# A change to a kernel

A Trainium2 kernel in raw Bass. Each change is traced through the code before it is run; then its result is given, and at the end why.

## The inputs

The reference program's inputs, by name, type and shape:

~~~text
L0_attn_x: float32 [8, 512, 128]
L0_attn_qkv_w: float32 [384, 128]
L0_attn_out_w: float32 [128, 128]
L0_attn_hex_w: float32 [6, 128]
L0_attn_hamming_lambda_logit: float32 []
L0_attn_q6_w: float32 [6, 128]
L0_attn_transforms: float32 [7, 6, 6]
L0_attn_transform_weights: float32 [16, 7]
L0_attn_scale_logit: float32 []
L0_attn_sips_alpha: float32 [1]
L0_attn_sips_beta: float32 [1]
L0_ffn_W_r: float32 [128, 128]
L0_ffn_W_k: float32 [128, 128]
L0_ffn_W_v: float32 [128, 128]
L0_ffn_mu_r: float32 [128]
L0_ffn_mu_k: float32 [128]
~~~

## The kernel

This version passes the check below. Parts that the changes do not touch are left out, as marked.

~~~python
from contextlib import ExitStack
import concourse.bass as bass
from concourse import mybir
from concourse.alu_op_type import AluOpType as ALU
ACT = mybir.ActivationFunctionType
# ... lines 6 to 25 stand in the diff
PAIRS = QUADS * PAIRS_PER_QUAD
LAST_OF_GROUP = [1, 1, 3, 3, 4]
PAIR_BUFFERS = 10
PSUM_PAIRS = 3
# ... lines 30 to 39 stand in the diff
    for t in range(PAIRS):
        uses += PREP_UNITS.get(t, []) if prep else []
        uses += POST_UNITS.get(t, []) if post else []
    return uses
class Side:
    def __init__(self, batches):
        self.last = batches - 1
        self.prologue = ["xT", "q", "k", "F", "G", "v"]
        self.first = period_uses(False, True)
# ... lines 49 to 64 left out
    def through(self, b, use):
        act = use in ACT_UNITS
        uses = self.uses(b)
        return self.start(b, act) + self.of(uses[:uses.index(use) + 1], act)
# ... lines 69 to 75 left out
        last = (self.uses(b - 1) if isinstance(b, int) else self.steady)[-1]
        assert last not in ACT_UNITS
        return False, self.start(b, False)
def build(nc, x, qkv_w, out_w, hex_w, lam_logit, q6_w, transforms, transform_weights, scale_logit,
          alpha, beta, w_r, w_k, w_v, mu_r, mu_k, out):
    B, T, D = x.shape
    H, NT = transform_weights.shape
    NB = hex_w.shape[0]
# ... lines 84 to 94 stand in the diff
        def sb(name, shape, dt=F32):
            return ctx.enter_context(nc.sbuf_tensor(name, shape, dt))
        def sem(name):
            return ctx.enter_context(nc.semaphore(name))
        raw = ctx.enter_context(nc.psum_tensor("raw", [P, PSUM_PAIRS, 1024], F32))
        side_bank = ctx.enter_context(nc.psum_tensor("side_bank", [P, 512], F32))
        sums = ctx.enter_context(nc.psum_tensor("sums", [P, 512], F32))
        ident = sb("ident", [P, P])
# ... lines 103 to 110 left out
        lat_map = sb("lat_map", [P, P])
        scal = sb("scal", [P, 4])
        tanhs = sb("tanhs", [P, 2])
        cols = sb("cols", [P, 8])
        mu = sb("mu", [P, 2])
        mu_prev = sb("mu_prev", [P, 2])
        tr_sb = sb("tr_sb", [NT, NB * NB])
        tw = sb("tw", [H, NT])
        tw_max = sb("tw_max", [H, 1])
        tw_exp = sb("tw_exp", [H, NT])
# ... lines 121 to 147 stand in the diff
        attnT = sb("attnT", [P, T])
        res = sb("res", [P, JB, D])
# ... lines 150 to 155 left out
        x1T = sb("x1T", [P, 1 + T])
        gated = sb("gated", [P, JB, D])
# ... lines 158 to 169 stand in the diff
        s_pool0 = sem("pool_setup")
        s_tanhs, s_twexp = sem("logit_tanhs"), sem("tw_exp_made")
# ... lines 172 to 178 stand in the diff
        scores_done = sem("scores_done")
        exp_done = sem("exp_done")
        mask_done = sem("mask_done")
        pv_done = sem("pv_done")
        sums_read = sem("sums_read")
        dve_unit = sem("dve_unit")
        act_unit = sem("act_unit")
# ... lines 186 to 198 stand in the diff
        bn_done, aggr_done = sem("bn_done"), sem("aggr_done")
        eps_done, rstd_done = sem("eps_done"), sem("rstd_done")
        centred = sem("centred")
        norm_done = sem("norm_done")
# ... lines 203 to 220 left out
        def pair_units(t):
            quad, p = divmod(t, PAIRS_PER_QUAD)
            if p < 2:
# ... lines 224 to 230 stand in the diff
        def pair_probs(t):
            return probs[:, t % PAIR_BUFFERS]
        def lagged(b, t, lag):
            return (b, t - lag) if t >= lag else (b - 1, t - lag + PAIRS)
        def stand_alone(eng):
            eng.sem_inc(passed, 1)
        @block.sync
        def _(sp):
# ... lines 239 to 340 stand in the diff
                if post:
                    store(b - 1)
            def store(n):
                sp.wait_ge(norm_done, 2 * (n + 1))
                stand_alone(sp)
# ... lines 346 to 352 stand in the diff
                period(i + 1, 0, True, True)
            period(B - 1, 1, True, False)
            for half, (_, bs, _) in enumerate(HALVES):
# ... lines 356 to 358 left out
        @block.tensor
# ... lines 360 to 402 stand in the diff
                pe.wait_ge(mask_done, PAIRS * b + last_of_group(t) + 1)
                if t == 0:
                    pe.wait_ge(dve_freed, side_units.through(b - 1, "v"))
                if t == PAIRS // 2 or (t == 0 and not (isinstance(b, int) and b == 0)):
# ... lines 407 to 417 stand in the diff
                              values[par][:, jb, 4 * quad + r, :], rhs, start=(s == 0 and p == 0),
                              stop=(s == 1 and p == PAIRS_PER_QUAD - 1), skip_group_check=True)
# ... lines 420 to 424 left out
            def four_transposes(o, src):
# ... lines 426 to 432 stand in the diff
                if use == "F" and isinstance(b, int) and b < 0:
                    pe.wait_ge(dve_freed, side_units.through(b, "xT"))
                elif before:
                    pe.wait_ge(act_freed if before[0] else dve_freed, before[1])
                done = act_unit if use in ACT_UNITS else dve_unit
# ... lines 438 to 443 left out
                elif use == "F":
                    last = mm(o, w_fT[:], xT[:])
                elif use == "v":
# ... lines 447 to 453 stand in the diff
                    last = four_transposes(o, lambda n: sums_sb[:, k, n * P:(n + 1) * P])
                elif use == "aT":
                    pe.wait_ge(dve_freed, side_units.through(b, "oT1"))
# ... lines 457 to 476 left out
            def values_of(b, par, step):
                for t in range(PAIRS):
                    if VALUES_STEPS[t] == step:
# ... lines 480 to 502 stand in the diff
                return last
# ... lines 504 to 510 stand in the diff
                side(-1, use)
            pe.wait_ge(s_dve0, DVE0_TW)
# ... lines 513 to 525 stand in the diff
            pe.wait_ge(s_zero, 2)
            transposed(raw[:, 2], [wo_perm] + [w_nat[:, n, :] for n in (4, 5, 6)]).then_inc(s_wT, 1)
# ... lines 528 to 578 left out
        def _(act):
            def tanh(b, t):
                act.wait_ge(raw_ready, PAIRS * b + t + 1)
                if not (isinstance(b, int) and b == 0 and t < PAIR_BUFFERS):
                    act.wait_ge(pv_done, PAIRS * b + last_of_group(t) - PAIR_BUFFERS + 1)
                nc.scalar.activation(pair_probs(t), raw[:, t % PSUM_PAIRS, :].rearrange("p (u i) -> p u i", u=2),
                                     ACT.Tanh).then_inc(tanh_done, 1)
# ... lines 586 to 600 stand in the diff
                    ins = nc.scalar.activation(r_tanh[:].rearrange("p n c -> p (n c)"), o, ACT.Tanh, scale=0.5)
                ins.then_inc(act_freed, 1)
# ... lines 603 to 612 stand in the diff
                    act.dma_start(x_nat[:], x[b + 1].rearrange("(n p) c -> p n c", p=P)).then_inc(x_in, 16)
                for t in range(PAIRS):
# ... lines 615 to 621 stand in the diff
            nc.scalar.activation(tw_exp[:], tw[:], ACT.Exp, bias=tw_max[:], scale=1.0 / TEMP,
# ... lines 623 to 630 stand in the diff
                period(i + 1, 0, True, True)
# ... lines 632 to 651 left out
        def _(pool):
# ... lines 653 to 663 left out
            def mask(b, t):
# ... lines 665 to 669 left out
                pool.wait_ge(exp_done, PAIRS * b + t + 1)
                stand_alone(pool)
                for v in blocks:
# ... lines 673 to 686 stand in the diff
                stand_alone(pool)
                nc.gpsimd.tensor_scalar(var_eps[:], mean_var[:, :, 1], LN_EPS, None, ALU.add).then_inc(eps_done, 1)
                pool.wait_ge(eps_done, m + 1)
                nc.gpsimd.tensor_tensor(rstd[:], var_eps[:], minus_half[:], ALU.pow).then_inc(rstd_done, 1)
            def norm(n, which):
# ... lines 692 to 696 left out
                nc.gpsimd.tensor_tensor(dst[:], dst[:], rstd[:].unsqueeze(2).broadcast_to([P, JB, D]),
                                        ALU.mult).then_inc(norm_done, 1)
# ... lines 699 to 718 stand in the diff
                period(i + 1, 0, True, True)
# ... lines 720 to 733 left out
        def _(dve):
            made = [0]
            def link(ins):
                made[0] += 1
                ins.then_inc(s_dve0, 1)
                dve.wait_ge(s_dve0, made[0])
            def mark(value):
                assert made[0] == value, (made[0], value)
# ... lines 742 to 749 left out
            def unit(b, use):
                dve.wait_ge(dve_unit, side_units.through(b, use))
                return side_place(b, use)
            def x_out(n):
                v.tensor_copy(xT[:], unit(n - 1, "xT")).then_inc(dve_freed, 1)
# ... lines 755 to 778 stand in the diff
                    dve.wait_ge(s_pool0, 3 + 4)
                else:
                    dve.wait_ge(pv_done, PAIRS * (n - 1))
                for s in range(2):
                    dst = values[parity[0]][:].rearrange("p j (k s r) m -> p (j k) s r m", k=2, s=2)
                    src = o.rearrange("p (j s r d) -> p j s r d", s=2, r=4, d=HD)
# ... lines 785 to 791 stand in the diff
            def normalise(n, k):
                o = unit(n + 1, f"oT{k}").rearrange("p (n q m) -> p n q m", n=JB, m=NP)
                v.reciprocal(den_inv[:, k], o[:, :, :, HD]).then_inc(den_done, 1)
# ... lines 795 to 817 left out
            def x1_out(n):
                v.tensor_copy(x1T[:, 1:1 + T], unit(n + 1, "x1T")).then_inc(dve_freed, 1)
            def gate(n):
                o = unit(n + 1, "kv").rearrange("p (n c) -> p n c", n=JB)
# ... lines 822 to 830 stand in the diff
            def period(b, par, post, prep):
                parity[0] = 1 - par
                for t in range(PAIRS):
# ... lines 834 to 837 left out
                    if t >= BIAS_LAG or post:
                        main(*lagged(b, t, BIAS_LAG))
                    for stage, *a in PREP.get(t, []) if prep else []:
# ... lines 841 to 870 stand in the diff
            dve.wait_ge(s_small, 16 * 5)
            link(v.tensor_reduce(tw_sum[:], tw[:], AX.X, ALU.max))
# ... lines 873 to 926 stand in the diff
            for k in range(2):
                for s in range(2):
                    src = w_nat[:, 3, :].rearrange("p (k s r d) -> p k s r d", k=2, s=2, r=4)[:, k, s]
# ... lines 930 to 935 left out
            for n, w in enumerate((w_r_mix, w_k_mix)):
                src = raw[:, 2, (n + 1) * P:(n + 2) * P]
# ... lines 938 to 1020 left out
~~~

## The check

Each version is built for the chip and then run in the instruction-level simulator with its race detector on. The run must end, and the outputs must be finite and agree with the reference within bounds. A version can fail by a data race, a semaphore race, a deadlock, NaN or inf, wrong values, a read of memory that it has not written, or a refusal by the build. The simulator fills memory that was never written with NaN and refuses most reads of bytes that still belong to an earlier tile. The race detector takes semaphore waits and drains, with what follows from them, as order. Queue order serves between TensorE's matmuls and transposes, except in the row-tile case below; on another engine it does not order a compute instruction's write after an earlier compute instruction's read, whatever the distance. It also counts as data races, when nothing orders them, two engines on one PSUM bank and 32-partition quadrant, reads included; two matmuls from different row tiles of one tiling mode into one bank and quadrant; and two Pool instructions in which different Q7 cores both read or both write the same 16 partitions, the cores being counted from each operand's start partition. A wait on an engine's compute instruction covers its earlier compute instructions. Most reads of SBUF or PSUM bytes last written under another tensor's name are refused, padding included.

## Change 1, to the kernel above

~~~diff
--- before.py
+++ after.py
@@ -6,20 +6,19 @@
 AX = mybir.AxisListType
 F32 = mybir.dt.float32
 BF16 = mybir.dt.bfloat16
-DVE0_ONES = 1
-DVE0_BETA = 6
-DVE0_WEIGHTS = 10
-DVE0_TWMAX = 12
-DVE0_TW = 17
-DVE0_TWT = 18
-DVE0_LATTICE = 19
-DVE0_ABS = 20
-DVE0_SHIFT = 30
-DVE0_END = 37
+DVE0_BETA = 7
+DVE0_WEIGHTS = 11
+DVE0_TWMAX = 13
+DVE0_TW = 18
+DVE0_TWT = 19
+DVE0_LATTICE = 20
+DVE0_ABS = 22
+DVE0_SHIFT = 27
+DVE0_END = 34
 P = 128
-LEVELS = 3
 LN_EPS = 1e-5
 SAFE_SCORE = 75.0
+ROW_OF_ONES = 30.0
 TEMP = 0.5
 QUADS = 4
 PAIRS_PER_QUAD = 5
@@ -30,10 +29,9 @@
 BIAS_LAG = 1
 EXP_LAG = 3
 VALUES_STEPS = [6, 7, 7, 9, 11, 11, 12, 13, 14, 15, 16, 18, 19, 19, 19, 20, 20, 24, 25, 25]
-Q, K, J, G = range(4)
+Q, K, G = range(3)
 PREP_UNITS = {0: ["xT"], 1: ["F"], 2: ["q"], 3: ["G"], 5: ["k"], 6: ["v"]}
 POST_UNITS = {4: ["oT0"], 7: ["oT1"], 9: ["aT"], 11: ["y"], 14: ["x1T"], 16: ["kk"], 17: ["rr"], 18: ["kv"]}
-AHEAD_FIRST = [2, 3, 4, 7, 9, 18]
 ACT_UNITS = {"F", "kk", "rr"}
 def period_uses(post, prep):
     uses = []
@@ -84,11 +82,12 @@
     HD = D // H
     JB = T // P
     assert D == P and H == 4 * QUADS and JB == 4 and B % 2 == 0
-    QK_ROWS = LEVELS * LEVELS * HD
-    LAT_ROWS = LEVELS * LEVELS * NB
-    SHIFT_ROW = 2 * LAT_ROWS
-    BIAS_ROWS = SHIFT_ROW + LEVELS
-    HEX_J, HEX_I = 32, 96
+    GROUPS = H // 2
+    FEATS = 2 * NB
+    BIAS = FEATS + 1
+    ROW = 32
+    AT_J = 2 * ROW
+    LAT = NB * H
     NP = HD * 2
     side_units = Side(B)
     with ExitStack() as ctx:
@@ -121,27 +120,19 @@
         tw_sum = sb("tw_sum", [H, 1])
         tw_inv = sb("tw_inv", [H, 1])
         twT = sb("twT", [NT, H])
-        lat_abs = sb("lat_abs", [NB, H])
-        shift_col = sb("shift_col", [P, LEVELS, 1], BF16)
-        shift_f = sb("shift_f", [P, 2])
+        lat_abs = sb("lat_abs", [P, H])
         minus_half = sb("minus_half", [P, JB])
-        q_stack = [sb(f"q_stack{n}", [QK_ROWS, H * T], BF16) for n in range(2)]
-        k_stack = [sb(f"k_stack{n}", [QK_ROWS, H * T], BF16) for n in range(2)]
-        i_stack = [sb(f"i_stack{n}", [BIAS_ROWS, H * T], BF16) for n in range(2)]
-        j_stack = [sb(f"j_stack{n}", [BIAS_ROWS, T], BF16) for n in range(2)]
+        i_side = [sb(f"i_side{n}", [P, GROUPS * T]) for n in range(2)]
+        j_side = [sb(f"j_side{n}", [P, GROUPS * T]) for n in range(2)]
         values = [sb(f"values{n}", [P, JB, H, 32]) for n in range(2)]
         probs = sb("probs", [P, PAIR_BUFFERS, 2, T])
         w_nat = probs[:, 9].rearrange("p u (n c) -> p (u n) c", c=P)
         wo_perm = probs[:, 8, 0, 0:P]
         ones = probs[:, 8, 1, :]
-        ones_rows = probs[0:H, 7].rearrange("p u i -> p (u i)").bitcast(BF16)[:, 0:LEVELS * T]
-        shift_row = probs[0:1, 6].rearrange("p u i -> p (u i)").bitcast(BF16)[:, 0:LEVELS * T] \
-            .rearrange("p (l i) -> p l i", l=LEVELS)
+        shift_row = probs[0:1, 6, 0, 0:T]
         x_nat = sb("x_nat", [P, JB, D])
         xT = sb("xT", [P, T])
-        feats = sb("feats", [P, T])
-        whole = sb("whole", [P, 4, T])
-        parts = sb("parts", [P, 4, LEVELS, T], BF16)
+        whole = sb("whole", [P, 3, T])
         x_res = sb("x_res", [P, JB, D])
         sums_sb = sb("sums_sb", [P, 2, T])
         den_inv = sb("den_inv", [P, 2, JB, H // 2])
@@ -158,12 +149,6 @@
         k_act = sb("k_act", [P, T])
         r_tanh = sb("r_tanh", [P, JB, D])
         final = sb("final", [P, JB, D])
-        q_rows = nc.dram_tensor("q_rows", [LEVELS, LEVELS, P, T], BF16, kind="Internal").ap()
-        k_rows = nc.dram_tensor("k_rows", [LEVELS, LEVELS, P, T], BF16, kind="Internal").ap()
-        j_rows = nc.dram_tensor("j_rows", [LEVELS, P, T], BF16, kind="Internal").ap()
-        lattice_i = nc.dram_tensor("lattice_i", [LEVELS, LEVELS, NB * H, T], BF16, kind="Internal").ap()
-        hamming_i = nc.dram_tensor("hamming_i", [LEVELS, LEVELS, NB, T], BF16, kind="Internal").ap()
-        ones_dram = nc.dram_tensor("ones_dram", [H, LEVELS * T], BF16, kind="Internal").ap()
         s_w, s_wf, s_w_late = sem("w_in"), sem("feature_w_in"), sem("late_w_in")
         s_beta, s_small, s_ident, s_zero = sem("beta_in"), sem("small_in"), sem("ident_made"), sem("zeroed")
         s_wT = sem("w_transposed")
@@ -172,7 +157,7 @@
         s_dve0 = sem("dve_setup")
         s_twT, s_lat, s_bound = sem("tw_transposed"), sem("lattice_product"), sem("bound_product")
         s_consts = sem("consts_made")
-        s_ones_d, s_const_rows = sem("ones_in_dram"), sem("const_rows_in")
+        s_const_rows = sem("const_rows_in")
         raw_ready = sem("raw_ready")
         tanh_done = sem("tanh_done")
         bias_ready = sem("bias_ready")
@@ -186,13 +171,8 @@
         dve_freed = sem("dve_freed")
         act_freed = sem("act_freed")
         x_in = sem("x_in")
-        hi_done, mid_done = [sem(f"hi_done{n}") for n in range(4)], [sem(f"mid_done{n}") for n in range(4)]
-        rest_done, lo_done = [sem(f"rest_done{n}") for n in range(4)], [sem(f"lo_done{n}") for n in range(4)]
-        SCR_DMAS = [LEVELS, LEVELS, 1, 2 * LEVELS]
-        scr_in = [sem(f"scratch_in{n}") for n in range(4)]
-        STACK_DMAS = [1, 1, 2, 2]
-        stack_in = [sem(f"stack_in{n}") for n in range(4)]
-        first_qk, first_g, second_in = sem("first_qk_in"), sem("first_g_in"), sem("second_in")
+        LOADS = [2, 2, 4]
+        loaded = [sem(f"{name}_rows_in") for name in ("q", "k", "bias")]
         xres_in = sem("xres_in")
         den_done, attn_done = sem("den_done"), sem("attn_done")
         res_done = sem("res_done")
@@ -224,7 +204,7 @@
                 return [[(4 * quad + r, 0, 0, T)] for r in (2 * p, 2 * p + 1)]
             if p < 4:
                 return [[(4 * quad + r, 1, 0, 3 * P), (4 * quad + r, 3, 3 * P, P)] for r in (2 * p - 4, 2 * p - 3)]
-            return [[(4 * quad + r, 2, (r % 2) * 2 * P, 2 * P) for r in (2 * u, 2 * u + 1)] for u in range(2)]
+            return [[(4 * quad + r, 2, (r // 2) * 2 * P, 2 * P) for r in (u, u + 2)] for u in range(2)]
         def last_of_group(t):
             quad, p = divmod(t, PAIRS_PER_QUAD)
             return quad * PAIRS_PER_QUAD + LAST_OF_GROUP[p]
@@ -239,102 +219,61 @@
             sp.dma_start(x_nat[:], x[0].rearrange("(n p) c -> p n c", p=P)).then_inc(x_in, 16)
             sp.dma_start(w_nat[:, 0:3, :], qkv_w.rearrange("(t p) c -> p t c", p=P)).then_inc(s_w, 16)
             sp.wait_ge(s_zero, 1)
-            for at, w in ((0, q6_w), (HEX_J, hex_w)):
-                sp.dma_start(w_nat[at:at + LEVELS * NB, 7, :],
-                             w.unsqueeze(0).broadcast_to([LEVELS, NB, D])).then_inc(s_wf, 16)
-            sp.dma_start(w_nat[HEX_I:HEX_I + NB, 7, :], hex_w).then_inc(s_wf, 16)
+            for r in range(2):
+                for at, w in ((AT_J + ROW * r, q6_w), (AT_J + ROW * r + NB, hex_w)):
+                    sp.dma_start(w_nat[at:at + NB, 7, :], w).then_inc(s_wf, 16)
             sp.dma_start(scal[:, 3:4], beta.partition_broadcast(P)).then_inc(s_beta, 16)
             for n, s in enumerate((lam_logit, scale_logit, alpha)):
                 sp.dma_start(scal[:, n:n + 1], s.partition_broadcast(P)).then_inc(s_small, 16)
             sp.dma_start(tw[:], transform_weights).then_inc(s_small, 16)
             sp.dma_start(tr_sb[:], transforms.rearrange("t d e -> t (d e)")).then_inc(s_small, 16)
-            sp.wait_ge(s_dve0, DVE0_ONES)
-            sp.dma_start(ones_dram, ones_rows).then_inc(s_ones_d, 16)
-            for n, w in enumerate((out_w, w_r, w_k, w_v)):
-                sp.dma_start(w_nat[:, 3 + n, :], w).then_inc(s_w_late, 16)
-            sp.dma_start(mu[:, 0:1], mu_r.rearrange("(p a) -> p a", a=1)).then_inc(s_w_late, 16)
-            sp.dma_start(mu[:, 1:2], mu_k.rearrange("(p a) -> p a", a=1)).then_inc(s_w_late, 16)
-            sp.wait_ge(s_ones_d, 16)
-            for n in range(2):
-                sp.dma_start(i_stack[n][SHIFT_ROW:BIAS_ROWS, :],
-                             ones_dram.rearrange("h (l i) -> l h i", l=LEVELS)).then_inc(s_const_rows, 16)
-            def to_dram(kind):
-                done = scr_in[kind]
-                if kind == J:
-                    sp.dma_start(j_rows.rearrange("l p i -> p l i"), parts[:, J]).then_inc(done, 16)
-                    return
-                for copy in range(LEVELS):
-                    if kind == Q:
-                        sp.dma_start(q_rows[copy].rearrange("l p i -> p l i"), parts[:, Q]).then_inc(done, 16)
-                    elif kind == K:
-                        sp.dma_start(k_rows[:, copy].rearrange("l p i -> p l i"), parts[:, K]).then_inc(done, 16)
+            def late_weights():
+                for n, w in enumerate((out_w, w_r, w_k, w_v)):
+                    sp.dma_start(w_nat[:, 3 + n, :], w).then_inc(s_w_late, 16)
+                sp.dma_start(mu[:, 0:1], mu_r.rearrange("(p a) -> p a", a=1)).then_inc(s_w_late, 16)
+                sp.dma_start(mu[:, 1:2], mu_k.rearrange("(p a) -> p a", a=1)).then_inc(s_w_late, 16)
+            def load(kind, par):
+                for r in range(2):
+                    if kind == G:
+                        at = AT_J + ROW * r
+                        sp.dma_start(i_side[par][at:at + NB, :].rearrange("e (g i) -> e g i", i=T),
+                                     whole[r * LAT // 2:(r + 1) * LAT // 2, G, :]).then_inc(loaded[G], 16)
+                        sp.dma_start(i_side[par][at + NB:at + FEATS, :].rearrange("e (g i) -> e g i", i=T),
+                                     whole[LAT:LAT + NB, G, :].unsqueeze(1).broadcast_to([NB, GROUPS, T])
+                                     ).then_inc(loaded[G], 16)
                     else:
-                        sp.dma_start(lattice_i[copy].rearrange("l p i -> p l i"),
-                                     parts[0:NB * H, G]).then_inc(done, 16)
-                        sp.dma_start(hamming_i[copy].rearrange("l p i -> p l i"),
-                                     parts[HEX_I:HEX_I + NB, G]).then_inc(done, 16)
-            def load_stack(kind, par, ready, heads=(0, H)):
-                first, n = heads[0] * T, (heads[1] - heads[0]) * T
-                if kind in (Q, K):
-                    src = (q_rows if kind == Q else k_rows).rearrange("a b (d h) i -> (a b d) (h i)", h=H)
-                    sp.dma_start((q_stack if kind == Q else k_stack)[par][:, first:first + n],
-                                 src[:, first:first + n]).then_inc(ready, 16)
-                if kind == J:
-                    for at, row in ((0, 0), (LAT_ROWS, HEX_J)):
-                        sp.dma_start(j_stack[par][at:at + LAT_ROWS, :],
-                                     j_rows[:, row:row + LEVELS * NB, :]).then_inc(ready, 16)
-                if kind == G:
-                    sp.dma_start(i_stack[par][0:LAT_ROWS, first:first + n],
-                                 lattice_i.rearrange("a l (e h) i -> (a l e) (h i)", h=H)[:, first:first + n]
-                                 ).then_inc(ready, 16)
-                    sp.dma_start(i_stack[par][LAT_ROWS:SHIFT_ROW, first:first + n].rearrange("e (h i) -> e h i", i=T),
-                                 hamming_i.rearrange("a l e i -> (a l e) i").unsqueeze(1)
-                                 .broadcast_to([LAT_ROWS, n // T, T])).then_inc(ready, 16)
-            def stacks(n, par):
-                if isinstance(n, int) and n == 1:
-                    sp.wait_ge(first_qk, 16 * (STACK_DMAS[Q] + STACK_DMAS[K]))
-                    sp.wait_ge(first_g, 16 * STACK_DMAS[G])
-                    sp.wait_ge(second_in, 16 * (STACK_DMAS[Q] + STACK_DMAS[K] + STACK_DMAS[G]))
+                        side = (i_side if kind == Q else j_side)[par]
+                        sp.dma_start(side[ROW * r:ROW * r + HD, :].rearrange("d (g i) -> d g i", i=T),
+                                     whole[r * P // 2:(r + 1) * P // 2, kind, :]).then_inc(loaded[kind], 16)
+            def operands(n, par):
                 if not (isinstance(n, int) and n < 2):
                     sp.wait_ge(raw_ready, PAIRS * (n - 1))
                     stand_alone(sp)
                     sp.wait_ge(bias_ready, PAIRS * (n - 1))
                     stand_alone(sp)
-                for kind in (J, G, Q, K):
-                    sp.wait_ge(lo_done[kind], n + 1)
+                for kind, use in ((Q, "q"), (G, "G"), (K, "k")):
+                    sp.wait_ge(dve_freed, side_units.through(n - 1, use))
                     stand_alone(sp)
-                    sp.wait_ge(stack_in[kind], 16 * STACK_DMAS[kind] * n)
-                    to_dram(kind)
-                    sp.wait_ge(scr_in[kind], 16 * SCR_DMAS[kind] * (n + 1))
-                    load_stack(kind, par, stack_in[kind])
-            def first_stacks():
-                for kind in (Q, K):
-                    sp.wait_ge(lo_done[kind], 1)
-                    to_dram(kind)
-                for kind in (Q, K):
-                    sp.wait_ge(scr_in[kind], 16 * SCR_DMAS[kind])
-                    load_stack(kind, 0, first_qk, (0, 4))
-                for kind in (J, G):
-                    sp.wait_ge(lo_done[kind], 1)
-                    to_dram(kind)
-                sp.wait_ge(scr_in[J], 16 * SCR_DMAS[J])
-                load_stack(J, 0, stack_in[J])
-                sp.wait_ge(scr_in[G], 16 * SCR_DMAS[G])
-                load_stack(G, 0, first_g, (0, 4))
+                    load(kind, par)
+            def first_operands():
+                for kind, use in ((Q, "q"), (K, "k"), (G, "G")):
+                    sp.wait_ge(dve_freed, side_units.through(-1, use))
+                    load(kind, 0)
+                    if kind == K:
+                        late_weights()
                 sp.wait_ge(s_consts, 1)
                 for n in range(2):
-                    sp.dma_start(j_stack[n][SHIFT_ROW:BIAS_ROWS, :], shift_row).then_inc(s_const_rows, 16)
-                for kind in (Q, K, G):
-                    load_stack(kind, 0, second_in, (4, 8))
-                for kind in (Q, K, G):
-                    load_stack(kind, 0, stack_in[kind], (8, H))
+                    for r in range(2):
+                        at = AT_J + ROW * r + FEATS
+                        sp.dma_start(i_side[n][at:at + 1, :].rearrange("e (g i) -> e g i", i=T),
+                                     shift_row.unsqueeze(1).broadcast_to([1, GROUPS, T])).then_inc(s_const_rows, 16)
             def period(b, par, post, prep):
                 if post:
                     sp.wait_ge(dve_freed, side_units.start(b, False))
                     stand_alone(sp)
                     sp.dma_start(x_res[:], x[b - 1].rearrange("(n p) c -> p n c", p=P)).then_inc(xres_in, 16)
                 if prep:
-                    stacks(b + 1, 1 - par)
+                    operands(b + 1, 1 - par)
                 if post and not prep:
                     sp.wait_ge(dve_freed, side_units.through(b, "y"))
                     sp.dma_start(x_res[:], x[b].rearrange("(n p) c -> p n c", p=P)).then_inc(xres_in, 16)
@@ -346,7 +285,7 @@
                 sp.dma_start(out[n].rearrange("(n p) c -> p n c", p=P), final[:]).then_inc(stored, 16)
                 sp.wait_ge(stored, 16 * (n + 1))
                 stand_alone(sp)
-            first_stacks()
+            first_operands()
             period(0, 0, False, True)
             with sp.Fori(1, B - 2, 2) as i:
                 period(i, 1, True, True)
@@ -360,43 +299,63 @@
         def _(pe):
             def mm(o, lhsT, rhs, start=True, stop=True, **kw):
                 return nc.tensor.matmul(o, lhsT, rhs, start=start, stop=stop, **kw)
-            def scores(b, par, t):
+            def scores_wait(b, t):
                 first = isinstance(b, int) and b == 0
-                if first and t == 0:
-                    pe.wait_ge(first_qk, 16 * (STACK_DMAS[Q] + STACK_DMAS[K]))
-                elif first and t == PAIRS_PER_QUAD:
-                    pe.wait_ge(second_in, 16 * (STACK_DMAS[Q] + STACK_DMAS[K] + STACK_DMAS[G]))
-                elif t == (2 * PAIRS_PER_QUAD if first else 0):
-                    pe.wait_ge(stack_in[Q], 16 * STACK_DMAS[Q] * (b + 1))
-                    pe.wait_ge(stack_in[K], 16 * STACK_DMAS[K] * (b + 1))
+                if t == 0:
+                    pe.wait_ge(loaded[Q], 16 * LOADS[Q] * (b + 1))
+                    pe.wait_ge(loaded[K], 16 * LOADS[K] * (b + 1))
                 if first and t < PSUM_PAIRS:
                     pe.wait_ge(s_dve0, DVE0_END if t else DVE0_WEIGHTS)
                 else:
                     before = t - PSUM_PAIRS if t >= PSUM_PAIRS else \
                         max(o for o in range(PAIRS) if o % PSUM_PAIRS == t) - PAIRS
                     pe.wait_ge(scores_done, PAIRS * b + before + 1)
-                for u, bank in enumerate(pair_units(t)):
-                    for h, jb, at, n in bank:
-                        last = mm(raw[:, t % PSUM_PAIRS, 512 * u + at:512 * u + at + n],
-                                  k_stack[par][:, h * T + jb * P:h * T + (jb + 1) * P],
-                                  q_stack[par][:, h * T + jb * P:(h + 1) * T])
+            def biases_wait(b, t):
+                if t == 0:
+                    pe.wait_ge(loaded[G], 16 * LOADS[G] * (b + 1))
+                    pe.wait_ge(act_freed, side_units.through(b - 1, "F"))
+                if isinstance(b, int) and b == 0 and t == 0:
+                    pe.wait_ge(s_const_rows, 16 * 4)
+                pe.wait_ge(tanh_done, PAIRS * b + t + 1)
+            def score(par, t, u, n):
+                h, jb, at, width = pair_units(t)[u][n]
+                r, g = ROW * (h % 2), h // 2
+                return mm(raw[:, t % PSUM_PAIRS, 512 * u + at:512 * u + at + width],
+                          j_side[par][r:r + HD, g * T + jb * P:g * T + (jb + 1) * P],
+                          i_side[par][r:r + HD, g * T + jb * P:(g + 1) * T])
+            def bias(par, t, u, n):
+                h, jb, at, width = pair_units(t)[u][n]
+                r, g = AT_J + ROW * (h % 2), h // 2
+                return mm(raw[:, t % PSUM_PAIRS, 512 * u + at:512 * u + at + width],
+                          j_side[par][r:r + BIAS, jb * P:(jb + 1) * P],
+                          i_side[par][r:r + BIAS, g * T + jb * P:(g + 1) * T])
+            def pieces(t):
+                return len(pair_units(t)[0])
+            def scores(b, par, t):
+                scores_wait(b, t)
+                for n in range(pieces(t)):
+                    for u in range(2):
+                        last = score(par, t, u, n)
                 last.then_inc(raw_ready, 1)
             def biases(b, par, t):
-                first = isinstance(b, int) and b == 0
-                if t == 0:
-                    pe.wait_ge(stack_in[J], 16 * STACK_DMAS[J] * (b + 1))
-                if first and t == 0:
-                    pe.wait_ge(first_g, 16 * STACK_DMAS[G])
-                    pe.wait_ge(s_const_rows, 16 * 4)
-                elif t == (2 * PAIRS_PER_QUAD if first else 0):
-                    pe.wait_ge(stack_in[G], 16 * STACK_DMAS[G] * (b + 1))
-                pe.wait_ge(tanh_done, PAIRS * b + t + 1)
-                for u, bank in enumerate(pair_units(t)):
-                    for h, jb, at, n in bank:
-                        last = mm(raw[:, t % PSUM_PAIRS, 512 * u + at:512 * u + at + n],
-                                  j_stack[par][:, jb * P:(jb + 1) * P],
-                                  i_stack[par][:, h * T + jb * P:(h + 1) * T])
+                biases_wait(b, t)
+                for n in range(pieces(t)):
+                    for u in range(2):
+                        last = bias(par, t, u, n)
                 last.then_inc(bias_ready, 1)
+            def both(b, par, t, next_b, next_par, next_t):
+                biases_wait(b, t)
+                scores_wait(next_b, next_t)
+                for n in range(max(pieces(t), pieces(next_t))):
+                    for u in range(2):
+                        if n < pieces(t):
+                            last_bias = bias(par, t, u, n)
+                            if (n, u) == (pieces(t) - 1, 1):
+                                last_bias.then_inc(bias_ready, 1)
+                        if n < pieces(next_t):
+                            last = score(next_par, next_t, u, n)
+                            if (n, u) == (pieces(next_t) - 1, 1):
+                                last.then_inc(raw_ready, 1)
             def weighted(b, par, t):
                 quad, p = divmod(t, PAIRS_PER_QUAD)
                 k, s = divmod(quad, 2)
@@ -407,11 +366,11 @@
                     pe.wait_ge(sums_read, 2 * b + k)
                 first_pair = last_of_group(t) - (1 if p < 4 else 0)
                 def head(r, a, z):
-                    return pair_probs(first_pair + (r // 2 if p < 4 else 0))[:, r % 2 if p < 4 else r // 2, a:z]
+                    return pair_probs(first_pair + (r // 2 if p < 4 else 0))[:, r % 2, a:z]
                 jb, first, cols_of = [
                     (0, 0, lambda r: head(r, 0, T // 2)), (0, T // 2, lambda r: head(r, T // 2, T)),
                     (1, P, lambda r: head(r, 0, 3 * P)), (3, 3 * P, lambda r: head(r, 3 * P, T)),
-                    (2, 2 * P, lambda r: head(r, (r % 2) * 2 * P, (r % 2 + 1) * 2 * P))][p]
+                    (2, 2 * P, lambda r: head(r, (r // 2) * 2 * P, (r // 2 + 1) * 2 * P))][p]
                 for r in range(4):
                     rhs = cols_of(r)
                     last = mm(sums[32 * r:32 * r + 32, first:first + rhs.shape[-1]],
@@ -426,7 +385,7 @@
                 for n in range(JB):
                     last = nc.tensor.transpose(o[:, n * P:(n + 1) * P], src(n), ident[:])
                 return last
-            def side(b, use):
+            def side(b, use, par=1):
                 nx, pv = b + 1, b - 1
                 o = side_place(b, use)
                 before = side_units.before(b, use)
@@ -447,7 +406,7 @@
                     last = four(o, xT, wvT[:])
                 elif use == "G":
                     pe.wait_ge(act_freed, side_units.through(b, "F"))
-                    last = mm(o, lat_map[:], feats[:])
+                    last = mm(o, lat_map[AT_J:AT_J + FEATS, :], j_side[1 - par][AT_J:AT_J + FEATS, 0:T])
                 elif use in ("oT0", "oT1"):
                     k = int(use[-1])
                     pe.wait_ge(sums_read, 2 * pv + 1 + k)
@@ -480,23 +439,21 @@
                         weighted(b, par, t)
             def period(b, par, post, prep):
                 for t in range(PAIRS):
-                    def ahead():
-                        if t + 1 < PAIRS:
-                            scores(b, par, t + 1)
-                        elif prep:
-                            scores(b + 1, 1 - par, 0)
-                    if t >= BIAS_LAG or post:
-                        batch, pair = lagged(b, t, BIAS_LAG)
-                        biases(batch, par if t >= BIAS_LAG else 1 - par, pair)
-                    if t in AHEAD_FIRST:
-                        ahead()
+                    ahead = (b, par, t + 1) if t + 1 < PAIRS else (b + 1, 1 - par, 0) if prep else None
+                    behind = (b, par, t - BIAS_LAG) if t >= BIAS_LAG else \
+                        (b - 1, 1 - par, t - BIAS_LAG + PAIRS) if post else None
+                    if ahead and behind and ahead[2] >= 2:
+                        both(*behind, *ahead)
+                    else:
+                        if behind:
+                            biases(*behind)
+                        if ahead:
+                            scores(*ahead)
                     for use in (PREP_UNITS.get(t, []) if prep else []) + (POST_UNITS.get(t, []) if post else []):
-                        side(b, use)
+                        side(b, use, par)
                     if post:
                         values_of(b - 1, 1 - par, t + PAIRS)
                     values_of(b, par, t)
-                    if t not in AHEAD_FIRST:
-                        ahead()
             def transposed(out, names):
                 for n, src in enumerate(names):
                     last = nc.tensor.transpose(out[:, n * P:(n + 1) * P], src, ident[:])
@@ -504,7 +461,7 @@
             pe.wait_ge(s_ident, 1)
             side(-1, "xT")
             pe.wait_ge(s_w, 16)
-            pe.wait_ge(s_wf, 16 * 3)
+            pe.wait_ge(s_wf, 16 * 4)
             transposed(raw[:, 0], [w_nat[:, n, :] for n in (0, 1, 7, 2)]).then_inc(s_wT, 1)
             pe.wait_ge(s_dve0, DVE0_WEIGHTS)
             for use in ("q", "k", "F"):
@@ -513,13 +470,13 @@
             nc.tensor.transpose(raw[0:NT, 1, 0:H], tw[:], ident[0:H, 0:H]).then_inc(s_twT, 1)
             pe.wait_ge(s_dve0, DVE0_TWT)
             for e in range(NB):
-                last = mm(raw[0:NB, 1, 512 + e * H:512 + (e + 1) * H],
+                last = mm(raw[AT_J:AT_J + NB, 1, 512 + e * H:512 + (e + 1) * H],
                           tr_sb[:].rearrange("t (d e) -> t d e", e=NB)[:, :, e], twT[:])
             last.then_inc(s_lat, 1)
             pe.wait_ge(s_dve0, DVE0_LATTICE)
             side(-1, "G")
             pe.wait_ge(s_dve0, DVE0_ABS)
-            mm(raw[:, 1, 0:H], ones[0:NB, 0:P], lat_abs[:]).then_inc(s_bound, 1)
+            mm(raw[:, 1, 0:H], ones[AT_J:AT_J + NB, 0:P], lat_abs[AT_J:AT_J + NB, :]).then_inc(s_bound, 1)
             side(-1, "v")
             scores(0, 0, 0)
             pe.wait_ge(s_w_late, 16 * 6)
@@ -586,15 +543,15 @@
             def exp(b, t):
                 act.wait_ge(scores_done, PAIRS * b + t + 1)
                 nc.scalar.activation(pair_probs(t), pair_probs(t), ACT.Exp).then_inc(exp_done, 1)
-            def side(b, use):
-                nx, pv = b + 1, b - 1
-                early = isinstance(b, int) and b < 0
+            def side(b, use, par=1):
+                nx = b + 1
                 o = side_place(b, use)
                 act.wait_ge(act_unit, side_units.through(b, use))
                 if use == "F":
-                    if not early:
-                        act.wait_ge(lo_done[J], nx)
-                    ins = nc.scalar.activation(feats[:], o, ACT.Tanh)
+                    if not (isinstance(nx, int) and nx < 2):
+                        act.wait_ge(bias_ready, PAIRS * (nx - 1))
+                    ins = nc.scalar.activation(j_side[1 - par][AT_J:P, 0:T], o[AT_J:P], ACT.Tanh,
+                                               bias=cols[AT_J:P, 7:8])
                 elif use == "kk":
                     ins = nc.scalar.activation(k_act[:], o, ACT.Relu)
                 elif use == "rr":
@@ -603,10 +560,10 @@
                 if use == "kk":
                     act.wait_ge(act_freed, side_units.through(b, "kk"))
                     nc.scalar.activation(k_act[:], k_act[:], ACT.Square).then_inc(kact_done, 1)
-            def sides(b, t, post, prep):
+            def sides(b, par, t, post, prep):
                 for use in (PREP_UNITS.get(t, []) if prep else []) + (POST_UNITS.get(t, []) if post else []):
                     if use in ACT_UNITS:
-                        side(b, use)
+                        side(b, use, par)
             def period(b, par, post, prep):
                 if prep:
                     act.wait_ge(dve_unit, side_units.start(b, False))
@@ -615,7 +572,7 @@
                     tanh(b, t)
                     if t >= EXP_LAG or post:
                         exp(*lagged(b, t, EXP_LAG))
-                    sides(b, t, post, prep)
+                    sides(b, par, t, post, prep)
             act.wait_ge(s_small, 16 * 5)
             nc.scalar.activation(tanhs[:], scal[:, 0:2], ACT.Tanh, scale=0.5).then_inc(s_tanhs, 1)
             act.wait_ge(s_dve0, DVE0_TWMAX)
@@ -623,8 +580,7 @@
                                  accum_out=tw_sum[:]).then_inc(s_twexp, 1)
             side(-1, "F")
             act.wait_ge(s_dve0, DVE0_SHIFT)
-            nc.scalar.activation(shift_row, shift_col[0:1].broadcast_to([1, LEVELS, T]),
-                                 ACT.Copy).then_inc(s_consts, 1)
+            nc.scalar.activation(shift_row, cols[0:1, 6:7].broadcast_to([1, T]), ACT.Copy).then_inc(s_consts, 1)
             period(0, 0, False, True)
             with act.Fori(1, B - 2, 2) as i:
                 period(i, 1, True, True)
@@ -673,14 +629,6 @@
                     last = nc.gpsimd.affine_select(out=v, in_=v, compare_op=ALU.is_ge, fill=0.0, base=0,
                                                    pattern=[[0, v.shape[1]], [1, P]], channel_multiplier=-1)
                 last.then_inc(mask_done, 1)
-            def rest(n, kind):
-                pool.wait_ge(hi_done[kind], n + 1)
-                nc.gpsimd.tensor_tensor(whole[:, kind, :], feats[:] if kind == J else whole[:, kind, :],
-                                        parts[:, kind, 0, :], ALU.subtract).then_inc(rest_done[kind], 1)
-            def lo(n, kind):
-                pool.wait_ge(mid_done[kind], n + 1)
-                nc.gpsimd.tensor_tensor(parts[:, kind, 2, :], whole[:, kind, :], parts[:, kind, 1, :],
-                                        ALU.subtract).then_inc(lo_done[kind], 1)
             def inv_std(n, which):
                 m = 2 * n + which
                 pool.wait_ge(aggr_done, JB * (m + 1))
@@ -699,20 +647,13 @@
             def gated_residual(n):
                 pool.wait_ge(dve_freed, side_units.through(n + 1, "kv"))
                 nc.gpsimd.tensor_tensor(res[:], gated[:], x1[:], ALU.add).then_inc(gate_done, 1)
-            PREP = {2: [(rest, J)], 3: [(rest, G)], 4: [(rest, Q), (lo, J)], 5: [(lo, G)], 6: [(rest, K), (lo, Q)],
-                    8: [(lo, K)]}
             POST = {11: [(inv_std, 0)], 12: [(norm, 0)], 18: [(gated_residual,)], 19: [(inv_std, 1), (norm, 1)]}
             def period(b, par, post, prep):
                 for t in range(PAIRS):
                     if t >= EXP_LAG or post:
                         mask(*lagged(b, t, EXP_LAG))
-                    for stage, *a in PREP.get(t, []) if prep else []:
-                        stage(b + 1, *a)
                     for stage, *a in POST.get(t, []) if post and (prep or t < PAIRS - 1) else []:
                         stage(b - 1, *a)
-            for kind in (K, J):
-                rest(0, kind)
-                lo(0, kind)
             period(0, 0, False, True)
             with pool.Fori(1, B - 2, 2) as i:
                 period(i, 1, True, True)
@@ -755,24 +696,11 @@
             def projected(n, kind):
                 o = unit(n - 1, "qk"[kind])
                 if not (isinstance(n, int) and n == 0):
-                    dve.wait_ge(lo_done[kind], n)
+                    dve.wait_ge(loaded[kind], 16 * LOADS[kind] * n)
                 if kind == Q:
                     v.tensor_scalar(whole[:, Q, :], o, cols[:, 2:3], None, ALU.mult).then_inc(dve_freed, 1)
                 else:
                     v.tensor_copy(whole[:, K, :], o).then_inc(dve_freed, 1)
-            def hi(n, kind):
-                if kind in (Q, K):
-                    dve.wait_ge(dve_freed, side_units.through(n - 1, "qk"[kind]))
-                elif kind == G:
-                    dve.wait_ge(dve_freed, side_units.through(n - 1, "G"))
-                else:
-                    dve.wait_ge(act_freed, side_units.through(n - 1, "F"))
-                if not (isinstance(n, int) and n == 0):
-                    dve.wait_ge(scr_in[kind], 16 * SCR_DMAS[kind] * n)
-                v.tensor_copy(parts[:, kind, 0, :], feats[:] if kind == J else whole[:, kind, :]).then_inc(hi_done[kind], 1)
-            def mid(n, kind):
-                dve.wait_ge(rest_done[kind], n + 1)
-                v.tensor_copy(parts[:, kind, 1, :], whole[:, kind, :]).then_inc(mid_done[kind], 1)
             def values_in(n):
                 o = unit(n - 1, "v")
                 if isinstance(n, int) and n < 2:
@@ -785,7 +713,10 @@
                     last = v.tensor_copy(dst[:, :, s, :, NP * s:NP * s + HD], src[:, :, s])
                 last.then_inc(dve_freed, 1)
             def features_i(n):
-                v.tensor_copy(whole[:, G, :], unit(n - 1, "G")).then_inc(dve_freed, 1)
+                o = unit(n - 1, "G")
+                if not (isinstance(n, int) and n == 0):
+                    dve.wait_ge(loaded[G], 16 * LOADS[G] * n)
+                v.tensor_copy(whole[:, G, :], o).then_inc(dve_freed, 1)
             def sums_out(n, k):
                 dve.wait_ge(pv_done, PAIRS * n + (k + 1) * PAIRS // 2)
                 v.tensor_copy(sums_sb[:, k, :], sums[:]).then_inc(sums_read, 1)
@@ -822,9 +753,7 @@
                 dve.wait_ge(act_freed, side_units.through(n + 1, "rr"))
                 v.scalar_tensor_tensor(out=gated[:], in0=r_tanh[:], scalar=1.0, in1=o, op0=ALU.add,
                                        op1=ALU.mult).then_inc(dve_freed, 1)
-            PREP = {0: [(x_out,)], 2: [(projected, Q), (hi, J)], 3: [(features_i,), (hi, G)],
-                    4: [(hi, Q), (mid, J)], 5: [(projected, K), (mid, G)], 6: [(values_in,), (hi, K), (mid, Q)],
-                    8: [(mid, K)]}
+            PREP = {0: [(x_out,)], 2: [(projected, Q)], 3: [(features_i,)], 5: [(projected, K)], 6: [(values_in,)]}
             POST = {4: [(normalise, 0)], 7: [(normalise, 1)], 9: [(attn_out,)],
                     11: [(residual,), (stats, 0, 0), (stats, 0, 1), (moments, 0)], 14: [(x1_out,)],
                     18: [(gate,)], 19: [(stats, 1, 0), (stats, 1, 1), (moments, 1)]}
@@ -841,30 +770,24 @@
                         stage(b + 1, *a)
                     for stage, *a in POST.get(t, []) if post else []:
                         stage(b - 1, *a)
-            def rest_here(kind):
-                dve.wait_ge(hi_done[kind], 1)
-                w = whole[:, kind, :]
-                v.tensor_tensor(w, w, parts[:, kind, 0, :], ALU.subtract).then_inc(rest_done[kind], 1)
-            def lo_here(kind):
-                dve.wait_ge(mid_done[kind], 1)
-                v.tensor_tensor(parts[:, kind, 2, :], whole[:, kind, :], parts[:, kind, 1, :],
-                                ALU.subtract).then_inc(lo_done[kind], 1)
             parity = [0]
             v.memset(w_nat[:, 7, :], 0.0).then_inc(s_zero, 1)
-            link(v.memset(ones_rows, 1.0))
-            mark(DVE0_ONES)
             link(v.memset(minus_half[:], -0.5))
             link(v.memset(x1T[:, 0:1], 0.0))
             link(v.memset(lat_map[:], 0.0))
             link(v.memset(ones, 1.0))
+            dve.wait_ge(s_ident, 1)
+            link(v.tensor_tensor(cols[:, 7:8], ident[:, AT_J + FEATS:AT_J + BIAS],
+                                 ident[:, AT_J + ROW + FEATS:AT_J + ROW + BIAS], ALU.add))
+            link(v.tensor_scalar(cols[:, 7:8], cols[:, 7:8], ROW_OF_ONES, None, ALU.mult))
             x_out(0)
             dve.wait_ge(s_beta, 16)
             link(v.reciprocal(cols[:, 2:3], scal[:, 3:4]))
             mark(DVE0_BETA)
             dve.wait_ge(s_wT, 1)
             for n, w in enumerate((wqT, wkT)):
-                link(v.tensor_copy(w[:].rearrange("p (d h) -> p d h", h=H),
-                                   raw[:, 0, n * P:(n + 1) * P].rearrange("p (h d) -> p d h", h=H)))
+                link(v.tensor_copy(w[:].rearrange("p (r d g) -> p r d g", r=2, d=HD),
+                                   raw[:, 0, n * P:(n + 1) * P].rearrange("p (g r d) -> p r d g", r=2, d=HD)))
             link(v.tensor_copy(w_fT[:], raw[:, 0, 2 * P:3 * P]))
             link(v.tensor_copy(wvT[:], raw[:, 0, 3 * P:4 * P]))
             mark(DVE0_WEIGHTS)
@@ -873,54 +796,40 @@
             link(v.tensor_scalar(tw_max[:], tw_sum[:], -1.0 / TEMP, None, ALU.mult))
             mark(DVE0_TWMAX)
             projected(0, Q)
-            hi(0, Q)
-            rest_here(Q)
-            mid(0, Q)
             projected(0, K)
-            hi(0, K)
-            lo_here(Q)
             dve.wait_ge(s_tanhs, 1)
             link(v.tensor_scalar(cols[:, 0:1], tanhs[:, 0:1], 0.25, 0.25, ALU.mult, ALU.add))
             link(v.tensor_scalar(cols[:, 1:2], tanhs[:, 1:2], 1.0 / NB, 1.0 / NB, ALU.mult, ALU.add))
             dve.wait_ge(s_ident, 1)
-            link(v.tensor_scalar(lat_map[HEX_I:P, HEX_I:P], ident[HEX_I:P, HEX_I:P], cols[HEX_I:P, 0:1], None,
-                                 ALU.mult))
+            link(v.tensor_scalar(lat_map[AT_J:AT_J + ROW, LAT:LAT + NB], ident[AT_J:AT_J + ROW, AT_J + NB:AT_J + FEATS],
+                                 cols[AT_J:AT_J + ROW, 0:1], None, ALU.mult))
             dve.wait_ge(s_twexp, 1)
             link(v.reciprocal(tw_inv[:], tw_sum[:]))
             link(v.tensor_scalar(tw[:], tw_exp[:], tw_inv[:], None, ALU.mult))
             mark(DVE0_TW)
-            mid(0, K)
             dve.wait_ge(s_twT, 1)
             link(v.tensor_copy(twT[:], raw[0:NT, 1, 0:H]))
             mark(DVE0_TWT)
-            hi(0, J)
             dve.wait_ge(s_lat, 1)
-            link(v.tensor_scalar(lat_map[0:NB, 0:NB * H], raw[0:NB, 1, 512:512 + NB * H], cols[0:NB, 1:2], None,
-                                 ALU.mult))
+            link(v.tensor_scalar(lat_map[AT_J:AT_J + NB, 0:LAT].rearrange("d (r e g) -> d r e g", r=2, e=NB),
+                                 raw[AT_J:AT_J + NB, 1, 512:512 + LAT].rearrange("d (e g r) -> d r e g", r=2, e=NB),
+                                 cols[AT_J:AT_J + NB, 1:2], None, ALU.mult))
             mark(DVE0_LATTICE)
-            link(v.tensor_reduce(lat_abs[:], lat_map[0:NB, 0:NB * H].rearrange("d (e h) -> d h e", h=H), AX.X,
-                                 ALU.add, apply_absolute_value=True))
+            for r in range(2):
+                link(v.tensor_reduce(lat_abs[AT_J:AT_J + NB, r * GROUPS:(r + 1) * GROUPS],
+                                     lat_map[AT_J:AT_J + NB, r * LAT // 2:(r + 1) * LAT // 2].rearrange(
+                                         "d (e g) -> d g e", e=NB), AX.X, ALU.add, apply_absolute_value=True))
             mark(DVE0_ABS)
             link(v.scalar_tensor_tensor(out=cols[:, 3:4], in0=scal[:, 2:3], scalar=-1.0, in1=scal[:, 2:3],
                                         op0=ALU.mult, op1=ALU.max))
             link(v.scalar_tensor_tensor(out=cols[:, 4:5], in0=cols[:, 0:1], scalar=float(NB), in1=cols[:, 3:4],
                                         op0=ALU.mult, op1=ALU.add))
             features_i(0)
-            hi(0, G)
-            mid(0, J)
-            rest_here(G)
-            mid(0, G)
-            lo_here(G)
             dve.wait_ge(s_bound, 1)
             link(v.tensor_reduce(cols[:, 5:6], raw[:, 1, 0:H], AX.X, ALU.max))
             link(v.scalar_tensor_tensor(out=cols[:, 6:7], in0=cols[:, 4:5], scalar=-1.0, in1=cols[:, 5:6],
                                         op0=ALU.mult, op1=ALU.subtract))
             link(v.tensor_scalar(cols[:, 6:7], cols[:, 6:7], SAFE_SCORE, 0.0, ALU.add, ALU.min))
-            link(v.tensor_copy(shift_col[:, 0], cols[:, 6:7]))
-            link(v.tensor_tensor(shift_f[:, 0:1], cols[:, 6:7], shift_col[:, 0], ALU.subtract))
-            link(v.tensor_copy(shift_col[:, 1], shift_f[:, 0:1]))
-            link(v.tensor_tensor(shift_f[:, 1:2], shift_f[:, 0:1], shift_col[:, 1], ALU.subtract))
-            link(v.tensor_copy(shift_col[:, 2], shift_f[:, 1:2]))
             mark(DVE0_SHIFT)
             values_in(0)
             dve.wait_ge(s_w_late, 16 * 6)
~~~

### Trace

1. Hunks in order.
   - Constants: the `DVE0_*` marks are renumbered, `LEVELS` goes, `ROW_OF_ONES` comes.
   - `Q, K, G`; `AHEAD_FIRST` is dropped. New sizes are `GROUPS`, `FEATS`, `BIAS`, `ROW`, `AT_J`, `LAT`.
   - fp32 `i_side`/`j_side` replace the bf16 stacks; `feats`, `parts` and the DRAM scratch go. `loaded` replaces `scr_in`, `stack_in`, `hi_done` to `lo_done`.
   - `pair_units` and `weighted` are re-indexed for p=4.
   - SP gets new loads. PE gets row-tiled `score`/`bias` and the interleaved `both`.
   - ACT writes F into `j_side`. Pool and DVE lose the splitting stages. DVE setup gains `cols[:,7:8]` and new layouts.

2. Sizes. D=128 and H=16 give HD=8. The old `HEX_I`=96 equal to NB*H gives NB=6. So FEATS=12, BIAS=13, LAT=96, AT_J=64. SBUF use falls: six 16 KiB stacks become four 16 KiB sides.

3. DVE marks by hand: minus_half 1, x1T 2, lat_map 3, ones 4, cols7 5 and 6, reciprocal 7 (BETA). Weights take 8 to 11, tw_max 13. cols0 14, cols1 15, lat_map 16, tw_inv 17, tw 18. twT 19, lattice 20, abs 21 and 22. Two more make 24, then 25, 26, 27 (SHIFT). END stays SHIFT+7, since 30 to 37 becomes 27 to 34. Every `mark` agrees.

4. Head layout. `"p (g r d) -> p r d g"` puts head h=2g+r, element d, at partition 64r+8d+g. `load` reads `whole[64r:64r+64]` as 64 rows into `[8,(8,512)]`, and row 8d+g lands at row d, group g. `score` uses `r=32*(h%2)`, `g=h//2`: matching. The shapes differ in rank, but passing code already copied `[54,512]` from `[3,18,512]`. Both SBUF patterns keep partitions in dim 0, as the Trainium skill's SBUF page requires.

5. Bias layout. Raw holds e*16+h at partitions 64..69; `"d (e g r) -> d r e g"` places it at 48r+8e+g, and `whole[48r:48r+48]` loads to rows e. Hex: `ident[64:96,70:76]` puts cols0 at rows 70..75, columns 96..101; `whole[96:102]` goes to rows 70..75 and 102..107. The j features come from w_nat rows 64..75 and 96..107, so the contraction pairs the same features.

6. Who writes j rows 76 and 108? Weights there are zero from the memset, ident columns 76 and 108 sum to one at those partitions, times 30, and Tanh gives 1. The i rows 76 and 108 come from four DMAs of `shift_row`, matched by `16 * 4`. Thus K=13 rows 64..76 and 96..108 are all written. cols7 is link 6; ACT waits for 13 before F. The lattice reads stop at row 75, all covered by the lat_map memset.

7. Could different row tiles meet in one bank? Scores use rows 0/32, biases 64/96. For p<4 bank u holds heads of parity u; for p=4, `r in (u, u + 2)` keeps parity u. So a bank sees one row tile per phase. Bias after score in the bank goes through `tanh_done`; the next score goes through `scores_done`. In `both`, t=1 uses slots 0 and 2, t=10 slots 0 and 2 (pairs 9 and 11), t=18 slots 2 and 1. At t=0 with post, pairs 19 and 1 share slot 1, and at t=19 pairs 18 and 0 share slot 0, but `ahead[2] >= 2` is false there, so bias goes first and the score waits for its reader.

8. Setup banks: raw[:,1] first half has the tw transpose (row tile 0), then the bound product from row 64. Between them stands DVE0_ABS, beyond twT's read. The second half has six products from row tile 0 only; pair 1 waits DVE0_END. G's operands both start at 64, its output spans 128 partitions, and its wait on `act_freed` orders j_side. `side_place` is not printed.

9. Does `weighted` find the new p=4 place? Head r is bank r%2, columns (r//2)*256: `head(r, (r // 2) * 2 * P, ...)` with `r % 2` agrees. The mask's block list is left out; the geometry in each bank is still two 256-column blocks.

10. Buffer reuse. Batch n uses side n%2. SP waits raw_ready and bias_ready at 20(n-1), the end of batch n-2. ACT's F write waits bias_ready 20(nx-1), the same point; for nx=1 the buffer is fresh. `side(-1)` with par=1 writes buffer 0, period(0,0) writes buffer 1, period(i,1) buffer 0. Bias reads wait `act_freed` through(b-1,"F") and loaded[G] 64(b+1), for 2x2 loads. Q and K wait 32(b+1). DVE overwrites `whole` only after loaded at LOADS*16*n, so shared counts never mix two batches.

11. Deadlock? ACT F at step 1 of period b needs bias pair 19 of b-1, issued at PE step 0 after an earlier tanh. `both` at step t needs tanh(t-1) and, from t=2 on, scores_done(t-2). DVE's main(t-2) runs in its step t-1, after stages whose PE units precede step t. tanh(10) needs pv_done 2, values step 7; tanh(15) needs 7, step 12; tanh(20) needs 12, step 18; tanh(29) needs 20, step 25, before step 30. Values at step 20 need mask 17 (pair 16), hence tanh(19), from a score issued at step 18. No cycle.

12. Setup order: SP loads q, k, late weights, then waits for G. DVE reaches features_i(0) before its s_w_late wait, PE issues G before its own, and ACT makes shift_row after SHIFT. No circle. The shift_row bytes lie in probs 6; tanh(6) follows raw_ready 7, and PE waited s_const_rows before score 2. Late w_nat slots 3..6 are read after s_w_late.

13. Operands: ACT's 64..127 access, DVE's 32 rows from 64 and six rows from 64 all start on quadrants. Matmul row tile 96 is among the starts the TensorE page names. The lattice tensor_scalar has three free dims; the Trainium skill does not give its limit, while tensor_copy already takes three here. DVE's ident use waits `s_ident`. The removed `pv` and `early` have no printed use left.

14. Weighing: no fault found. The riskiest new access is four row tiles interleaved in `both`, closed by the parity-split `pair_units` and the `ahead[2] >= 2` test. Left-out lines and pattern limits leave some doubt. A pass is forecast.

Verdict before the run: it passes the check (chance of passing: 80 in 100).

### Result

The version passed the check. It also gave the right result on a Trainium2 chip.

## Why change 1 passed

A near version deadlocked:

~~~text
DeadlockException: Deadlock detected!
simulate(): machine quiescent with 40 timeline(s) still parked — deadlock:
  Core 0: PE waits for DVE, DVE waits for PE.
  The program has branches, so an instruction said to be still to come may never run.
  Core 0: PE is stuck at I-519 (Matmult, kernel.py:301): scores_done (Sem120) is 18 and must be >= 19. DVE I-3122 (TensorScalarPtr, kernel.py:687) wo
~~~

From that version to this one:

~~~diff
--- before.py
+++ after.py
@@ -443,10 +443,11 @@
                     behind = (b, par, t - BIAS_LAG) if t >= BIAS_LAG else \
                         (b - 1, 1 - par, t - BIAS_LAG + PAIRS) if post else None
-                    if ahead and behind:
+                    if ahead and behind and ahead[2] >= 2:
                         both(*behind, *ahead)
-                    elif ahead:
-                        scores(*ahead)
                     else:
-                        biases(*behind)
+                        if behind:
+                            biases(*behind)
+                        if ahead:
+                            scores(*ahead)
                     for use in (PREP_UNITS.get(t, []) if prep else []) + (POST_UNITS.get(t, []) if post else []):
                         side(b, use, par)
~~~

The easiest place to break was PE's wait order where a batch begins. `both` calls `biases_wait` and `scores_wait` before it issues any matmul. With three `raw` slots and 20 pairs, a new batch's pair 0 takes slot 0, last used by pair 18, and pair 1 takes slot 1, last used by pair 19. Those are exactly the pairs that `behind` names at `t` = 19 and at `t` = 0 with `post`.

For batch 1, pair 0, `before` is 18 - 20 = -2, so the score waits for `scores_done` >= 20 - 2 + 1 = 19. The 19th increment needs DVE to read pair 18 after its bias, and in `both` that bias stands behind the wait. The message agrees: `scores_done (Sem120) is 18 and must be >= 19`, PE waiting for DVE and DVE for PE.

The line `if ahead and behind and ahead[2] >= 2:` sends both cases to the branch that issues `biases(*behind)` first. From pair 2 on, the awaited pair is older than `behind`: pair 2 needs pair 17 of the previous batch, while `behind` is pair 0, and from pair 3 on the awaited pair is one older than `behind`. The rule comes from the code and the message: a wait ahead of instructions on an in-order queue must not depend on them.

The row tiles interleaved in `both` stay in different banks, because `behind` and `ahead` then use different slots and within a pair each bank holds heads of one parity.

The trace in hindsight. The forecast was right. Step 7 decided it: it found that pairs 19 and 1 share slot 1 and pairs 18 and 0 share slot 0, and that `ahead[2] >= 2` puts the bias first. It came to the line through bank sharing and did not spell out the cycle; step 11 gave the general wait on the pair two back and left the boundary to step 7. 

Step 8 left `side_place` open, step 9 the mask's block list, and step 13 the limit on free dimensions. The pass settles these for the build and the simulator, and the chip run gave the right result.

To carry over. When two streams of one engine are merged so that both waits precede both bodies, compute at each batch boundary which pair the slot wait names, and check that it is not the pair whose matmuls stand behind that wait.
